# A change to a kernel

A Trainium2 kernel in raw Bass. Each change is traced through the code before it is run; then its result is given, and at the end why.

## The kernel

This version passes the check below. Parts that the changes do not touch are left out, as marked.

~~~python
import math
from contextlib import ExitStack
import numpy as np
import concourse.bass as bass
from concourse import mybir
F32 = mybir.dt.float32
BF16 = mybir.dt.bfloat16
ALU = mybir.AluOpType
ACT = mybir.ActivationFunctionType
AX_X = mybir.AxisListType.X
B, C, T, V = 4, 64, 128, 64
D = 64
PATCH, STRIDE, PAD = 16, 8, 8
# ... lines 14 to 19 left out
S = TOK + TXT
# ... lines 21 to 25 left out
G = SP // NG
# ... lines 27 to 29 left out
DI, DS, DTR, KC = 128, 32, 16, 4
NSEG = B * NG
NRING = 4
DB = 32
NQ = DB // (128 // DS)
NSTEP = DI // (128 // DS) // 2
# ... lines 36 to 48 left out
WEIGHTS = [("Wq", 128), ("Wk", 128), ("Wv", 128), ("Wi", 128), ("Wf", 128), ("Wo", 128), ("Wr", E), ("ebias", 128),
           ("Win", 2 * DI), ("XB", 128), ("XC", 128), ("XD", 128), ("WdtT", DI), ("WoutT", 2 * 128), ("FF1", 128),
           ("FF2", 128), ("wr", 2 * 128), ("w1", 2 * HF), ("w2", 2 * D), ("ident", 128), ("ones", 128),
           ("cmask", HC), ("hmask", 2), ("eyes", DS), ("eyes8", E), ("after", 128), ("order", NT), ("b2row", D), ("brow", E), ("A_log", DS),
# ... lines 53 to 62 left out
def build(nc, x, txt, wdft, wts, wexp, bn, out, dbg=None):
    lay, nw = places(WEIGHTS)
    elay, ne = places(EXPERTS)
    with ExitStack() as ctx:
# ... lines 67 to 69 left out
        def s(name):
            if name not in sems:
                sems[name] = ctx.enter_context(nc.semaphore(name))
            return sems[name]
        PS = ctx.enter_context(nc.psum_tensor("PS", [128, 8, 512], F32))
# ... lines 75 to 85 left out
        Wt = sb("token_weights", [128, PATCH * 128])
# ... lines 87 to 94 left out
        aneg = sb("A_negative", [128, DS])
# ... lines 96 to 102 left out
        Wtok = Wt[:, 0:RH * 128].rearrange("p (r h o) -> p r h o", r=RH, h=2)
# ... lines 104 to 112 left out
        UMc = big[:, NPAIR * D * NC:].rearrange("p (a i c) -> p a i c", a=NPAIR, i=D)
        lagmem = big[:, NPAIR * D * NC:]
        prod = [lagmem[:, i * SP:(i + 1) * SP] for i in range(4)]
        term = [lagmem[:, (4 + i) * SP:(5 + i) * SP] for i in range(2)]
        rows_t = [Wt[:, i * 256:(i + 1) * 256] for i in range(2)]
        spread = [Wt[:, 512 + i * 256:768 + i * 256] for i in range(4)]
        khalf = [Wt[:, 1536 + i * 256:1792 + i * 256].rearrange("p (b h j) -> p b h j", b=2, h=2) for i in range(2)]
        qdiag = [a.rearrange("p a t -> p (a t)").rearrange("p (c b r) -> p c b r", b=2, r=L) for a in (P8, P10)]
        INTER_BANKS = (4, 5, 0, 1, 2, 3)
        CB = 512 // (2 * L)
        IB = -(-(NC - 1) // CB)
        NL = NPAIR * L
        EW = big[:, 0:ne]
        def ew(name, e):
            a = elay[name][0] + e * 128
            return EW[:, a:a + 128]
        def twin(a, i):
            return a.rearrange("p a t -> p (a t)")[:, i * NPAIR * G:(i + 1) * NPAIR * G].rearrange("p (a t) -> p a t", a=NPAIR)
        h1b, h2b, hwb = P2, P3, P4
        gate = P6.rearrange("p a t -> p (a t)")
        lg = gate[:, 0:NT * E].rearrange("p (j e) -> p j e", e=E)
        gmax, gsum = gate[:, 128:128 + NT], gate[:, 160:160 + NT]
        parts = gate[:, 256:256 + NT * 32].rearrange("p (j r) -> p j r", r=32)
        part_bf = [gate[:, 1024 + i * 64:1024 + i * 64 + NT * E // 2].bitcast(BF16).rearrange("p (j e) -> p j e", e=E)
                   for i in range(2)]
        wTb = P5[:, 1, 0:SP // 2].bitcast(BF16)
        wT = P5[:, 0, :]
        pick8 = big[:, ne:ne + E * 64].bitcast(BF16)
        tstart = [min(128 * j, SP - 128) for j in range(NT)]
        def batch_array(i, b):
            return big[:, (4 * i + b) * SP:(4 * i + b + 1) * SP]
        assert 16 * SP <= 2 * NPAIR * D * NC
        B4, C4 = (pool_[:, a:a + 2].rearrange("p s a t -> p (s a t)") for a in (1, 3))
        def b4(seg):
            return B4[:, (seg % B) * SP + (seg // B) * G:(seg % B) * SP + (seg // B + 1) * G]
        def c4(seg):
            return C4[:, (seg % B) * SP + (seg // B) * G:(seg % B) * SP + (seg // B + 1) * G]
        pick = Wt[0:3 * DB, 0:NQ * 64].bitcast(BF16)
        win_tap = Wt[:, NQ * 64:NQ * 64 + KC * DI]
        stack_own = sb("spread_rows", [128, 2, NJ * G])
        stack = [[a.rearrange("p (j t) -> p j t", j=NJ) for a in two]
# ... lines 154 to 160 stand in the diff
        def inputs_to(t):
            return t - t % 4 + order.index(t % 4) + 1
        def own_to(t):
            return t + 1 - (t + 1) // 4
        def high(a):
            return a.bitcast(BF16).rearrange("p (t two) -> p t two", two=2)[:, :, 1]
        diagD = sb("D_diagonal", [128, 128])
        work = pool_[:, 5:9].rearrange("p s a t -> p (s a t)")
        dlo = [P10.rearrange("p a t -> p (a t)")[:, i * G:(i + 1) * G] for i in range(2)]
        def soft(i, k):
            a = (i * 2 + k % 2 if i < 2 else 2 + i) * B * G
# ... lines 172 to 181 stand in the diff
        def at(i, seg):
            a = (4 * i + seg % B) * SP + (seg // B) * G
            return big[:, a:a + G]
        def at_k(i, k):
            return big[:, 4 * i * SP:4 * (i + 1) * SP].rearrange("p (b t) -> p b t", b=B)[:, :, k * G:(k + 1) * G]
        TOK_BANKS = ((0, 1, 2), (3, 6, 7), (4, 5, 6), (7, 0, 1))
        wrow = [(P5, P6)[b // 2][:, b % 2] for b in range(B)]
        hid = [P7, P8, P9, P10]
        RES = big[:, 0:B * NT * D].rearrange("p (b j d) -> p b j d", b=B, j=NT)
        beats = [big[:, 4096 + i * 640:4096 + i * 640 + SP // 2].bitcast(BF16) for i in range(3)]
        later = Wt[:, 0:SP]
        ROWS = [(128, [(b, 4 * i + j) for j in range(4)]) for b in range(B) for i in range(2)] + \
               [(LAST, [(b, NT - 1) for b in range(B)])]
        RANK_BANKS = (3, 6)
        RESID = [(p, j, nj, n) for p in range(NPAIR) for j, nj, n in ((0, 4, 128), (4, 4, 128), (NT - 1, 1, LAST))]
        groups = [(p, k) for p in range(NPAIR) for k in range(NG)]
        NGR = len(groups)
        def cols(k):
            return slice(k * G, (k + 1) * G)
        def half(b):
            return slice(64 * (b % 2), 64 * (b % 2) + 64)
        def block_pieces(b, h):
            b0, b1, b2 = TOK_BANKS[b]
            return [(b0, 1, 0, 7), (b1, 0, 7, 8), (b2, 0, 15, 1)] if h else [(b0, 0, 0, 8), (b1, 0, 8, 8)]
        def chunks(a):
            return a.rearrange("p (c r) -> p c r", r=L)
        def stepper(eng, name):
            n = [0]
            def step(ins):
                n[0] += 1
                ins.then_inc(s(name), 1)
                eng.wait_ge(s(name), n[0])
            return step
        def seq_of(e):
            return e * 128, min(128, SP - e * 128)
        def ln_mean(pe, n, g):
            p, k = groups[g]
            if g >= 2:
                pe.wait_ge(s("ln_centred"), NGR * (n - 1) + g - 1)
            nc.tensor.matmul(PS[:, g % 2, 0:G], w("ones"), H[:, p, cols(k)], start=True, stop=True).then_inc(s("ln_mean"), 1)
        def ln_var(pe, n, g, sq):
# ... lines 223 to 231 left out
        def ln_log(act, n, g, rs):
            p, k = groups[g]
            act.wait_ge(s("ln_var"), NGR * (n - 1) + g + 1)
            nc.scalar.activation(rs[:, p, cols(k)], PS[:, 2 + g % 2, 0:G], ACT.Ln, bias=EPS5, scale=1.0 / D).then_inc(s("ln_ln"), 1)
        def ln_root(act, n, gs, rs):
            act.wait_ge(s("ln_ln"), NGR * (n - 1) + gs[-1] + 1)
            for g in gs:
                p, k = groups[g]
                nc.scalar.activation(rs[:, p, cols(k)], rs[:, p, cols(k)], ACT.Exp, scale=-0.5).then_inc(s("ln_rs"), 1)
        def ln_centre(dve, n, g, xc):
            p, k = groups[g]
            dve.wait_ge(s("ln_mean"), NGR * (n - 1) + g + 1)
            nc.vector.scalar_tensor_tensor(xc[:, p, cols(k)], PS[:, g % 2, 0:G], -1.0 / D, H[:, p, cols(k)],
                                           ALU.mult, ALU.add).then_inc(s("ln_centred"), 1)
# ... lines 246 to 270 left out
        def _(sp):
# ... lines 272 to 293 left out
            for seg in range(NSEG):
# ... lines 295 to 299 left out
                if seg >= 2:
                    sp.wait_ge(s("x_spread"), NSTEP * (seg - 1))
                    sp.wait_ge(s("dt_spread"), NSTEP * (seg - 1))
# ... lines 303 to 317 left out
        def _(pe):
# ... lines 319 to 461 left out
            def both_pairs(bank, weight, data, start, stop):
                for p in range(NPAIR):
                    for b2 in range(2):
                        last = nc.tensor.matmul(PS[half((b2 + p) % 2), bank + p, 0:G], weight[half(b2), 64 * b2:64 * b2 + 64],
# ... lines 466 to 547 left out
            def dt_in(u):
                pe.wait_ge(s("dlo_ev"), u + 1)
                for b2 in range(2):
                    last = nc.tensor.matmul(PS[:, 4 + b2, 0:G], w("WdtT")[DB * b2:DB * b2 + DB], dlo[u % 2][DB * b2:DB * b2 + DB],
                                            start=True, stop=True)
                last.then_inc(s("dt_ps"), 1)
            def c_in(u):
                pe.wait_ge(s("b_ev"), u + 1)
                for b2 in range(2):
                    last = nc.tensor.matmul(PS[:, 6 + b2, 0:G], w("XC"), u_of(u, b2), start=True, stop=True)
                last.then_inc(s("c_ps"), 1)
            conv_in(0)
            gate_in(0)
            for u in range(NPAIR * NG):
                if u + 1 < NPAIR * NG:
                    conv_in(u + 1)
                low_rank(u)
                if u + 1 < NPAIR * NG:
                    gate_in(u + 1)
                b_in(u)
                dt_in(u)
                c_in(u)
            pe.wait_ge(s("pick_ready"), 1)
            pe.wait_ge(s("dt_abs"), NPAIR * NG)
            pe.wait_ge(s("dt_relu"), NPAIR * NG)
            pe.wait_ge(s("c_ev"), NPAIR * NG)
            pe.wait_ge(s("diag_ready"), 1)
            def spread_input(t):
                seg, i = t // NSTEP, t % NSTEP
                if i == 3:
                    pe.wait_ge(s(f"stack_in{seg % 2}"), STACKED * (seg // 2 + 1))
                if t % 4 == 0:
                    pe.wait_ge(s("x_moved"), t // 4 + 1)
                elif t % 4 < 3:
                    pe.wait_ge(s("b_used"), own_to(t - 1))
                elif t > 3:
                    pe.wait_ge(s("b_used"), own_to(t - 5))
                for h in range(2):
                    last = nc.tensor.matmul(PS[:, 2 + h, 0:G], pick[:, (i // 2) * 128:(i // 2 + 1) * 128],
                                            high(stack[seg % 2][1][0:3 * DB, 2 * (i % 2) + h]), start=True, stop=True)
                last.then_inc(s("x_spread"), 1)
# ... lines 589 to 597 stand in the diff
                if seg >= 2:
                    pe.wait_ge(s("ys_ready"), seg - 1)
                nc.tensor.matmul(PS[:, seg % 2, 0:G], diagD[:, :], at(0, seg), start=True, stop=False,
                                 skip_group_check=True)
            def add_y(t):
                seg, i = t // NSTEP, t % NSTEP
                if i == 0:
                    start_y(seg)
                pe.wait_ge(s("hc_ready"), t + 1)
                for h in range(2):
                    r = DB * (2 * (i % 2) + h)
                    last = nc.tensor.matmul(PS[r:r + DB, seg % 2, 0:G], w("ysel")[:, (i // 2) * DB:(i // 2 + 1) * DB],
                                            hcbuf[t % NRING][:, h, :], start=False, stop=(i == NSTEP - 1 and h == 1),
                                            skip_group_check=True)
                last.then_inc(s("y_added"), 1)
            spread_input(3)
            for t in range(NSEG * NSTEP):
                if not shared(t):
                    spread_input(t)
                elif t + 4 < NSEG * NSTEP:
                    spread_input(t + 4)
                spread_step(t)
                if t % 2 == 0 and t >= 4:
                    add_y(t - 4)
                    add_y(t - 3)
            for t in range(NSEG * NSTEP - 4, NSEG * NSTEP):
                add_y(t)
            pe.wait_ge(s("ys_ready"), NSEG)
            for g in range(NGR + 2):
                if g < NGR:
                    p, k = groups[g]
                    if g >= 2:
                        pe.wait_ge(s("mo_ev"), g - 1)
                    for b2 in range(2):
                        last = nc.tensor.matmul(PS[:, g % 2, 0:G], w("WoutT")[:, b2 * 128:(b2 + 1) * 128],
                                                batch_array(3, 2 * p + b2)[:, cols(k)], start=(b2 == 0), stop=(b2 == 1))
                    last.then_inc(s("mo_ps"), 1)
                if 1 <= g <= NGR:
                    p, k = groups[g - 1]
                    pe.wait_ge(s("mo_ev"), g)
                    if g >= 3:
# ... lines 639 to 714 left out
            for b in range(B):
# ... lines 716 to 718 left out
                for j in range(NT):
# ... lines 720 to 727 left out
                    for work, args in steps[j]:
                        work(*args)
# ... lines 730 to 732 left out
        def _(act):
            step = stepper(act, "act_step")
            def f(o, i, fn, **kw):
                return nc.scalar.activation(o, i, fn, **kw)
# ... lines 737 to 740 left out
            def pad(b):
                act.wait_ge(s(f"x_in{b}"), 32)
                for hh in range(2):
                    ins = f(xs[half(hh), b, NP_], xs[64:128, b, NP_ - 1, RH - 1:RH, :].to_broadcast([64, RH, V]), ACT.Copy)
                ins.then_inc(s("x_pad"), 1)
            def shift_block(b):
                act.wait_ge(s("tok_ps"), b + 1)
                for bank, m, n, nm in block_pieces(b, 1 - b % 2):
                    ins = f(shifted[half(b), b // 2, n * V:(n + nm) * V], PS[half(1 - b), bank, m * V:(m + nm) * V], ACT.Copy)
                ins.then_inc(s("tok_shift"), 1)
            def gates(p):
                for k in range(NG):
                    m = p * 3 * NG + k
                    act.wait_ge(s("gates_ps"), m + 1)
                    f(li[:, p, cols(k)], PS[:, 4 + m % 2, 0:G], ACT.Tanh, bias=gbias[:, 0:1], scale=0.1).then_inc(s("gates_ev"), 1)
# ... lines 756 to 760 left out
                if p == NPAIR - 1:
                    act.wait_ge(s("gates_ev"), (p * 3 + 2) * NG)
                    step(f(fs, fs, ACT.Exp, scale=-1.0))
# ... lines 764 to 791 left out
            f(fs, fs, ACT.Exp).then_inc(s("factors"), 1)
            act.wait_ge(s("exponents"), 2)
            f(li, li, ACT.Exp).then_inc(s("factors"), 1)
# ... lines 795 to 798 left out
            step(f(rden, rden, ACT.Ln))
            f(rden, rden, ACT.Exp, scale=-1.0).then_inc(s("rden_ready"), 1)
# ... lines 801 to 803 left out
            for n in range(NL):
# ... lines 805 to 807 left out
                f(chunks(ve[:, p, :])[:, :, L - 1 - lag], chunks(WV[lag % 2][:, p, :])[:, :, L - 1],
                  ACT.Copy).then_inc(s("lag_ve"), 1)
            act.wait_ge(s("lag_sum"), NL - NPAIR)
            act.wait_ge(s("lag_ps"), NL)
            for u in range(NPAIR * NT + 1):
                if u < NPAIR * NT:
# ... lines 814 to 818 left out
                    f(rows_t[u % 2][0:n, :], PS[0:n, 6 + u % 2, 0:256], ACT.Copy).then_inc(s("rows_ev"), 1)
                if u >= 1:
                    p, j = (u - 1) // NT, (u - 1) % NT
                    ncs = seq_of(j)[1] // L
                    for b2 in range(2):
                        y = 2 * (u - 1) + b2
                        act.wait_ge(s("u_mm"), y + 1)
                        for hh in range(2):
                            nch = min(HC, ncs - hh * HC)
                            c0 = 8 * j + hh * HC
                            ins = f(UMc[half(b2), p, :, c0:c0 + nch],
                                    PS[half(hh), y % 4, 0:nch * D].rearrange("q (c i) -> q i c", i=D), ACT.Copy)
                        ins.then_inc(s("u_ev"), 1)
            for p in range(NPAIR):
                for i in range(IB):
                    c0, c1 = 1 + i * CB, min(1 + (i + 1) * CB, NC)
                    act.wait_ge(s("inter_ps"), p * IB + i + 1)
                    for b2 in range(2):
                        ins = f(WV[0][half(b2), p, c0 * L:c1 * L].rearrange("q (c r) -> q c r", r=L),
                                PS[0:64, INTER_BANKS[(p * IB + i) % 6], 0:(c1 - c0) * 2 * L].rearrange("q (c b r) -> q c b r", b=2, r=L)[:, :, b2],
                                ACT.Copy)
# ... lines 840 to 843 left out
            for g, (p, k) in enumerate(groups):
                act.wait_ge(s("msq_ps"), g + 1)
                f(fs[:, p, cols(k)], PS[:, 6 + g % 2, 0:G], ACT.Ln, bias=EPS8, scale=RMS_SCALE / D).then_inc(s("rms_ev"), 1)
            act.wait_ge(s("rms_ev"), NGR)
            for p, k in groups:
                f(fs[:, p, cols(k)], fs[:, p, cols(k)], ACT.Exp, bias=HALF_LN, scale=-0.5).then_inc(s("rms_ready"), 1)
            ln_act(act, 2, P1, P2, P3)
            act.wait_ge(s("logits"), 1)
            f(lg, lg, ACT.Exp).then_inc(s("gate_exp"), 1)
            act.wait_ge(s("bn_ready"), 1)
            act.wait_ge(s("ln_out"), 2 * NGR)
            def hidden1(n):
# ... lines 856 to 859 left out
                f(twin(h1b, n % 2), PS[:, 2:4, 0:G], ACT.Relu, bias=bnb[:, 0, e:e + 1],
                  scale=bns[:, 0, e:e + 1]).then_inc(s("h1_ev"), 1)
            def hidden2(n):
# ... lines 863 to 866 left out
                f(twin(h2b, n % 2), PS[:, 4:6, 0:G], ACT.Relu, bias=bnb[:, 1, e:e + 1],
                  scale=bns[:, 1, e:e + 1]).then_inc(s("h2_ev"), 1)
# ... lines 869 to 873 left out
            f(aneg[:, :], w("A_log"), ACT.Exp).then_inc(s("a_exp"), 1)
# ... lines 875 to 881 left out
                act.wait_ge(s("z_ps"), u + 1)
                f(pair_cols(3, u), PS[:, 2:4, 0:G], ACT.Silu).then_inc(s("z_ev"), 1)
            def left(u):
                act.wait_ge(s("dlo_ps"), u + 1)
                if u >= 2:
                    act.wait_ge(s("dt_ps"), u - 1)
                f(dlo[u % 2][0:2 * DB], PS[0:2 * DB, 4, 0:G], ACT.Copy).then_inc(s("dlo_ev"), 1)
            def magnitude(u):
                p, k = u % NPAIR, u // NPAIR
                act.wait_ge(s("dt_ps"), u + 1)
                if k >= 2:
                    act.wait_ge(s("dt_series"), k - 1)
                f(soft(0, k)[:, 2 * p:2 * p + 2, :], PS[:, 4:6, 0:G], ACT.Abs, bias=col("b_dt")).then_inc(s("dt_abs"), 1)
            def logarithms(k):
                exp_ln_tables()
                act.wait_ge(s("dt_abs"), NPAIR * (k + 1))
                f(soft(0, k), soft(0, k), ACT.Exp, scale=-1.0).then_inc(s("dt_exp"), 1)
                act.wait_ge(s("dt_exp"), k + 1)
                if k:
                    act.wait_ge(s("dt_sum"), k)
                f(soft(2, k), soft(0, k), ACT.Ln, bias=ONE).then_inc(s("dt_log"), 1)
            def square(k):
                act.wait_ge(s("dt_low"), k + 1)
                act.wait_ge(s("dt_log"), k + 1)
                f(soft(0, k), soft(3, k), ACT.Square, bias=SQB, scale=SQS).then_inc(s("dt_square"), 1)
            conv_out(0)
            gate_out(0)
            for u in range(NPAIR * NG):
                if u and u % 2 == 0:
                    logarithms(u // 2 - 1)
                left(u)
                if u + 1 < NPAIR * NG:
                    conv_out(u + 1)
                    gate_out(u + 1)
                magnitude(u)
                if u and u % 2 == 0:
                    square(u // 2 - 1)
            logarithms(NG - 1)
            square(NG - 1)
            def decay(t):
                seg, i = t // NSTEP, t % NSTEP
# ... lines 923 to 930 stand in the diff
                if t >= 4:
                    act.wait_ge(s("bx_ready"), t // 4)
# ... lines 933 to 940 stand in the diff
                    move_input(t + 4)
# ... lines 942 to 947 stand in the diff
                    act.wait_ge(s("mo_ps"), g + 1)
                    f(P1[:, p, cols(k)], PS[:, g % 2, 0:G], ACT.Copy).then_inc(s("mo_ev"), 1)
                if g >= 2:
                    p, k = groups[g - 2]
                    act.wait_ge(s("ff2_ps"), g - 1)
                    f(P4[:, p, cols(k)], PS[:, 4 + g % 2, 0:G], ACT.Sigmoid, bias=col("ff2b")).then_inc(s("ff2_ev"), 1)
            exp_ln_tables()
            ln_act(act, 4, P1, P2, P3)
            def weight_columns(b):
                act.wait_ge(s("wcol_ps"), b + 1)
                f(wcol[:, b, 0:NT - 1], PS[:, 2, b * NT:b * NT + NT - 1], ACT.Copy)
                f(wcol[0:LAST, b, NT - 1:NT], PS[0:LAST, 2, b * NT + NT - 1:b * NT + NT], ACT.Copy).then_inc(s("wcol_ev"), 1)
            for b in range(B):
                for k in range(NG):
                    m = b * NG + k
                    act.wait_ge(s("wrow_ps"), m + 1)
                    f(wrow[b][:, cols(k)], PS[:, m % 2, 0:G], ACT.Identity, bias=col("br")).then_inc(s("wrow_ev"), 1)
                if b:
                    weight_columns(b - 1)
            weight_columns(B - 1)
            def residual_part(i):
                pr, j0, nj, n = RESID[i]
                act.wait_ge(s("resid_ps"), i + 1)
                f(RES[0:n, 2 * pr:2 * pr + 2, j0:j0 + nj, :].rearrange("q b j d -> q j b d"),
                  PS[0:n, i % 2, 0:nj * 128].rearrange("q (j b d) -> q j b d", j=nj, b=2), ACT.Copy).then_inc(s("resid_ev"), 1)
            for b in range(B):
                for y in range(2 * NG):
                    m = b * 2 * NG + y
                    act.wait_ge(s("hid_ps"), m + 1)
                    f(hid[b][:, y // NG, cols(y % NG)], PS[:, 4 + m % 2, 0:G], ACT.Gelu_apprx_tanh,
                      bias=col("b1a" if y < NG else "b1b")).then_inc(s("hid_ready"), 1)
                    if b == 0 and y:
                        residual_part(y - 1)
                if b == 0:
                    residual_part(len(RESID) - 1)
        @block.gpsimd
        def _(pool):
            step = stepper(pool, "pool_step")
            def forward_decays():
                pool.wait_ge(s("ik_ready"), 1)
# ... lines 988 to 990 left out
                step(nc.gpsimd.tensor_copy(dc[:, :, :, 0], fc[:, :, :, 0]))
                for r in range(1, L):
                    step(nc.gpsimd.tensor_tensor(dc[:, :, :, r], dc[:, :, :, r - 1], fc[:, :, :, r], ALU.mult))
                step(nc.gpsimd.tensor_copy(dend[:, :, :], dc[:, :, :, L - 1]))
# ... lines 995 to 997 left out
                lag, p = n // NPAIR, n % NPAIR
                if n >= 4:
                    pool.wait_ge(s("lag_ps"), n - 3)
                nc.gpsimd.tensor_tensor(prod[n % 4][:, 0:NC * (L - lag)].rearrange("p (c r) -> p c r", r=L - lag),
                                        chunks(q_[:, p, :])[:, :, lag:L], chunks(k_[:, p, :])[:, :, 0:L - lag],
                                        ALU.mult).then_inc(s("lag_prod"), 1)
            pool.wait_ge(s("tok_ps"), 4)
            pool.wait_ge(s("qkv_ev"), 2 * NG)
            lag_product(0)
            lag_product(2)
            pool.wait_ge(s("qkv_ev"), 3 * NGR)
            pool.wait_ge(s("exponents"), 2)
            lag_product(1)
            lag_product(3)
            pool.wait_ge(s("factors"), 2)
            nc.gpsimd.tensor_tensor(v_, v_, li, ALU.mult).then_inc(s("iv_ready"), 1)
            for n in range(4, NL):
                lag_product(n)
                if n == NL // 2:
                    forward_decays()
            pool.wait_ge(s("lag_read"), NL)
            pool.wait_ge(s("lag_ve"), NL)
            for p in range(NPAIR):
                step(nc.gpsimd.memset((P8, P10)[p], 0.0))
                for b2 in range(2):
                    ins = nc.gpsimd.tensor_copy(qdiag[p][half(b2), :, b2], chunks(q_[half(b2), p, :]))
                ins.then_inc(s("qdiag_ready"), 1)
                pool.wait_ge(s("qdiag_ready"), p + 1)
            pool.wait_ge(s("states"), NPAIR)
            nc.gpsimd.tensor_copy(pick8.rearrange("p (e m) -> p e m", e=E),
                                  w("eyes8").unsqueeze(2).to_broadcast([128, E, 128])).then_inc(s("experts_zero"), 1)
            pool.wait_ge(s("gated"), NPAIR)
            pool.wait_ge(s("experts_zero"), 1)
            nc.gpsimd.memset(P5, 0.0).then_inc(s("experts_zero"), 1)
            pool.wait_ge(s("u_mm"), 4 * NT)
            pool.wait_ge(s("experts_zero"), 2)
            nc.gpsimd.tensor_copy(pick.rearrange("p (e m) -> p e m", e=DB),
                                  w("eyes")[0:3 * DB].unsqueeze(2).to_broadcast([3 * DB, DB, DS])).then_inc(s("pick_ready"), 1)
            nc.gpsimd.tensor_tensor(win_tap.rearrange("p (j e) -> p j e", j=KC), w("cwrow").rearrange("p (j e) -> p j e", j=KC),
                                    w("Win")[:, 0:DI].unsqueeze(1).to_broadcast([128, KC, DI]), ALU.mult).then_inc(s("win_ready"), 1)
            pool.wait_ge(s("gateT"), 2)
# ... lines 1039 to 1045 stand in the diff
                                        ALU.mult).then_inc(s("hc_ready"), 1)
# ... lines 1047 to 1053 stand in the diff
                if seg % B == 0:
                    pool.wait_ge(s("dt_ready"), seg // B + 1)
                if seg:
                    pool.wait_ge(s(f"stack_in{(seg - 1) % 2}"), STACKED * ((seg - 1) // 2 + 1))
                else:
                    pool.wait_ge(s("xc_ps"), NPAIR * NG)
                    pool.wait_ge(s("z_ps"), NPAIR * NG)
                for a in range(2):
                    nc.gpsimd.tensor_tensor(rest[a][0], at(1 + a, seg), high(at(1 + a, seg)), ALU.subtract).then_inc(s("rest_mid"), 1)
            def split_second(seg):
                pool.wait_ge(s("rest_mid"), 2 * (seg + 1))
                for a in range(2):
                    ins = nc.gpsimd.tensor_tensor(rest[a][1], rest[a][0], high(rest[a][0]), ALU.subtract)
                ins.then_inc(s("rest_ready"), 1)
            split_first(0)
            split_second(0)
            pool.wait_ge(s("dt_ready"), NG)
            pool.wait_ge(s("b_ev"), NPAIR * NG)
            for t in range(NSEG * NSTEP):
                if t % 4 == 0:
                    input_term(t + 3)
                output_term(t)
                if t % NSTEP == 0 and t // NSTEP < NSEG - 1:
                    split_first(t // NSTEP + 1)
                if t % NSTEP == 1 and t // NSTEP < NSEG - 1:
                    split_second(t // NSTEP + 1)
            pool.wait_ge(s("x_spread"), NSTEP * NSEG)
            pool.wait_ge(s("dt_spread"), NSTEP * NSEG)
            nc.gpsimd.memset(later[:, 128:SP], 1.0)
            nc.gpsimd.tensor_copy(later[:, 0:128], w("after")).then_inc(s("later_ready"), 1)
            pool.wait_ge(s("ln_out"), 4 * NGR)
            nc.gpsimd.tensor_tensor(P4, H[:, :, :], P1, ALU.add).then_inc(s("residual"), 1)
        @block.vector
        def _(dve):
            step = stepper(dve, "dve_step")
            tt = nc.vector.tensor_tensor
            stt = nc.vector.scalar_tensor_tensor
            ts = nc.vector.tensor_scalar
            for c_, v in zip((EPS5, EPS8, ONE, HALF_LN, LN_EDGE, SQB),
                             (1e-5, 1e-8 * RMS_SCALE, 1.0, 0.5 * math.log(RMS_SCALE), -math.log1p(EDGE), -0.75 * SQS)):
                nc.vector.memset(c_, v)
# ... lines 1095 to 1098 left out
            for hh in range(2):
                for bank in range(-(-NOG // 4)):
                    o0 = bank * 4 * OG
                    no = min(4 * OG, D - o0)
                    nc.vector.tensor_copy(Wtok[half(hh)].rearrange("p r h o -> p o h r")[:, o0:o0 + no],
                                          PS[half(hh), 4 + bank, 0:no * PATCH].rearrange("p (o h k r) -> p k o h r", h=2, k=2, r=RH)[:, hh]
                                          ).then_inc(s("wtok_sb"), 1)
            def tokens_dve(b):
                dve.wait_ge(s("tok_shift"), b + 1)
                Hp = H[half(b), b // 2, 0:TOK].rearrange("q (v n) -> q n v", n=NP_)
                for bank, m, n, nm in block_pieces(b, b % 2):
                    ins = tt(Hp[:, n:n + nm], PS[half(b), bank, m * V:(m + nm) * V].rearrange("q (n v) -> q n v", v=V),
                             shifted[half(b), b // 2, n * V:(n + nm) * V].rearrange("q (n v) -> q n v", v=V), ALU.add)
# ... lines 1112 to 1114 left out
            step(tt(gbias[:, 0:1], col("bi"), col("ib"), ALU.add))
# ... lines 1116 to 1119 left out
            def qkv(p):
                dve.wait_ge(s("ln_out"), (p + 1) * NG)
                dve.wait_ge(s("ln_var"), (p + 1) * NG)
                for r, (dst, bias, scale) in enumerate(((q_, "bq", 1.0), (k_, "bk", float(D) ** -0.5), (v_, "bv", 1.0))):
                    for k in range(NG):
                        m = (p * 3 + r) * NG + k
                        dve.wait_ge(s("qkv_ps"), m + 1)
                        ts(dst[:, p, cols(k)], PS[:, 6 + m % 2, 0:G], col(bias), scale, ALU.add, ALU.mult).then_inc(s("qkv_ev"), 1)
# ... lines 1128 to 1144 left out
            step(ts(li, li, 10.0, None, ALU.mult))
            dve.wait_ge(s("softplus"), 1)
            step(stt(lf, lf, -1.0, r_, ALU.mult, ALU.subtract))
            for p in range(NPAIR):
                step(nc.vector.tensor_tensor_scan(m_[:, p, :], lf[:, p, :], li[:, p, :], 0.0, ALU.add, ALU.max))
            nc.vector.tensor_copy(fs[:, :, 0:1], lf[:, :, 0:1])
            step(tt(fs[:, :, 1:], lf[:, :, 1:], m_[:, :, 0:SP - 1], ALU.add))
# ... lines 1152 to 1156 left out
            for p in range(NPAIR):
                step(nc.vector.tensor_tensor_scan(n_[:, p, :], fs[:, p, :], ik[:, p, :], 0.0, ALU.mult, ALU.add))
# ... lines 1159 to 1162 left out
            for n in range(NL):
# ... lines 1164 to 1183 left out
                tt(chunks(hr[:, p, :])[:, :, lag:L], chunks(hr[:, p, :])[:, :, lag:L],
                   tm.rearrange("q (c r) -> q c r", r=L - lag), ALU.add).then_inc(s("lag_sum"), 1)
            def state_scan(p):
                dve.wait_ge(s("decay_in"), 64)
                dve.wait_ge(s("u_ev"), 2 * NT * (p + 1))
                nc.vector.tensor_tensor_scan(UM[:, p, :], DBC[:, p, :], UM[:, p, :], 0.0, ALU.mult,
                                             ALU.add).then_inc(s("states"), 1)
# ... lines 1191 to 1210 left out
            for p in range(NPAIR):
                dve.wait_ge(s("inter_moved"), (p + 1) * IB)
                step(tt(WV[0][:, p, L:], WV[0][:, p, L:], dfw[:, p, L:], ALU.mult))
                step(tt(hr[:, p, L:], hr[:, p, L:], WV[0][:, p, L:], ALU.add))
                step(tt(hr[:, p, :], hr[:, p, :], rden[:, p, :], ALU.mult))
                tt(hr[:, p, :], hr[:, p, :], so[:, p, :], ALU.mult).then_inc(s("gated"), 1)
            dve.wait_ge(s("gated"), NPAIR)
            for g, (p, k) in enumerate(groups):
                dve.wait_ge(s("rms_ready"), g + 1)
                step(tt(hr[:, p, cols(k)], hr[:, p, cols(k)], fs[:, p, cols(k)], ALU.mult))
                stt(H[:, p, cols(k)], hr[:, p, cols(k)], col("ns"), H[:, p, cols(k)], ALU.mult, ALU.add
# ... lines 1222 to 1225 left out
            step(nc.vector.reciprocal(bns[:, :, :], bns[:, :, :]))
            step(tt(bns[:, :, :], bns[:, :, :], bnw[:, 2:4, :], ALU.mult))
            step(tt(bnb[:, :, :], bnw[:, 0:2, :], bnw[:, 6:8, :], ALU.subtract))
            step(tt(bnb[:, :, :], bnb[:, :, :], bns[:, :, :], ALU.mult))
            tt(bnb[:, :, :], bnb[:, :, :], bnw[:, 4:6, :], ALU.add).then_inc(s("bn_ready"), 1)
            wide = [128, NT, E]
            step(nc.vector.memset(gate[:, 256:256 + NT * 32], 0.0))
            dve.wait_ge(s("logit_ps"), 1)
            step(stt(lg, PS[:, 4, 0:NT * E].rearrange("q (j e) -> q j e", e=E), 1.0 / B,
                     w("brow").unsqueeze(1).to_broadcast(wide), ALU.mult, ALU.add))
            step(nc.vector.tensor_reduce(gmax, lg, AX_X, ALU.max))
            tt(lg, lg, gmax.unsqueeze(2).to_broadcast(wide), ALU.subtract).then_inc(s("logits"), 1)
            dve.wait_ge(s("gate_exp"), 1)
            step(nc.vector.tensor_reduce(gsum, lg, AX_X, ALU.add))
            step(nc.vector.reciprocal(gsum, gsum))
            step(tt(lg, lg, gsum.unsqueeze(2).to_broadcast(wide), ALU.mult))
            step(nc.vector.tensor_copy(part_bf[0], lg))
            step(tt(lg, lg, part_bf[0], ALU.subtract))
            nc.vector.tensor_copy(parts[:, :, 0:E], part_bf[0])
            step(nc.vector.tensor_copy(part_bf[1], lg))
# ... lines 1246 to 1253 left out
            for n in range(NG * E + 1):
# ... lines 1255 to 1261 left out
                if n and n % E == 0:
                    k = n // E - 1
                    dve.wait_ge(s("l3_ps"), n)
                    tt(H[:, 0, cols(k)], PS[:, 0, 0:G], H[:, 0, cols(k)], ALU.add)
                    for b2 in range(2):
                        ins = tt(H[half(b2), 1, cols(k)], PS[half(1 - b2), 1, 0:G], H[half(b2), 1, cols(k)], ALU.add)
# ... lines 1268 to 1271 left out
            ts(aneg[:, :], aneg[:, :], -1.0, None, ALU.mult).then_inc(s("a_ready"), 1)
# ... lines 1273 to 1278 left out
            def dt_out(u):
                p, k = u % NPAIR, u // NPAIR
                dve.wait_ge(s("dt_ps"), u + 1)
                dve.wait_ge(s("dt_abs"), u + 1)
                if k >= 2:
                    dve.wait_ge(s("dt_large"), k - 1)
                ts(soft(1, k)[:, 2 * p:2 * p + 2, :], PS[:, 4:6, 0:G], col("b_dt_low"), -math.log1p(EDGE),
                   ALU.add, ALU.max).then_inc(s("dt_relu"), 1)
            def c_out(u):
                p, k = u % NPAIR, u // NPAIR
                dve.wait_ge(s("c_ps"), u + 1)
                nc.vector.tensor_copy(C4[:, 2 * p * SP:2 * (p + 1) * SP].rearrange("q (b t) -> q b t", b=2)[:, :, cols(k)],
                                      PS[:, 6:8, 0:G]).then_inc(s("c_ev"), 1)
            def small_part(k):
                dve.wait_ge(s("dt_exp"), k + 1)
                if k:
                    dve.wait_ge(s("dt_series"), k)
                ts(soft(3, k), soft(0, k), EDGE, None, ALU.min).then_inc(s("dt_low"), 1)
            def large_part(k):
                dve.wait_ge(s("dt_log"), k + 1)
                dve.wait_ge(s("dt_relu"), NPAIR * (k + 1))
                stt(soft(2, k), soft(2, k), math.log1p(EDGE), soft(1, k), ALU.max, ALU.add).then_inc(s("dt_large"), 1)
            def steps_out(k):
                dt = at_k(1, k)
                dve.wait_ge(s("dt_square"), k + 1)
                stt(dt, soft(0, k), 0.8125, soft(3, k), ALU.add, ALU.mult).then_inc(s("dt_series"), 1)
                dve.wait_ge(s("dt_series"), k + 1)
                dve.wait_ge(s("dt_large"), k + 1)
                tt(dt, dt, soft(2, k), ALU.add).then_inc(s("dt_sum"), 1)
                dve.wait_ge(s("dt_sum"), k + 1)
                tt(at_k(2, k), dt, at_k(0, k), ALU.mult).then_inc(s("dt_ready"), 1)
            step(ts(col("b_dt_low"), col("b_dt"), -math.log1p(EDGE), None, ALU.add))
            for u in range(NPAIR * NG):
                if u and u % 2 == 0:
                    small_part(u // 2 - 1)
                    large_part(u // 2 - 1)
                if u > 1 and u % 2:
                    steps_out(u // 2 - 1)
                b_out(u)
                dt_out(u)
                c_out(u)
            small_part(NG - 1)
            large_part(NG - 1)
# ... lines 1322 to 1360 stand in the diff
                    p, k = groups[g - 1]
                    dve.wait_ge(s("ff1_ps"), g)
                    ts(P2[:, p, cols(k)], PS[:, 2 + (g - 1) % 2, 0:G], col("ff1b"), None,
                       ALU.add).then_inc(s("ff1_ev"), 1)
                    dve.wait_ge(s("ff1_ev"), g)
                    stt(P3[:, p, cols(k)], P2[:, p, cols(k)], 0.01, P2[:, p, cols(k)],
                        ALU.mult, ALU.max).then_inc(s("ff1_out"), 1)
                if g >= 2:
                    p, k = groups[g - 2]
                    dve.wait_ge(s("ff2_ev"), g - 1)
                    tt(H[:, p, cols(k)], H[:, p, cols(k)], P4[:, p, cols(k)], ALU.add).then_inc(s("mamba_out"), 1)
            dve.wait_ge(s("mamba_out"), NGR)
            dve.wait_ge(s("mo_ev"), NGR)
            dve.wait_ge(s("ff1_ps"), NGR)
            dve.wait_ge(s("ff2_ps"), NGR)
            ln_dve(dve, 4, P1, P3)
            dve.wait_ge(s("ln_out"), 4 * NGR)
            dve.wait_ge(s("later_ready"), 1)
            sel3, lost3 = (a[:, :].rearrange("q (b j) -> q b j", b=B) for a in (sel, lost))
            def select(b):
                dve.wait_ge(s("rank_ps"), NT * (b + 1))
                dve.wait_ge(s("beats_ready"), NT * (b + 1))
                for a, n in ((slice(0, NT - 1), 128), (slice(NT - 1, NT), LAST)):
                    sv = sel3[0:n, b, a]
                    step(tt(sv, PS[0:n, RANK_BANKS[b % 2], a], lost3[0:n, b, a], ALU.subtract))
                    step(tt(sv, sv, w("order")[0:n, a], ALU.is_lt))
                    last = tt(sv, sv, wcol[0:n, b, a], ALU.mult)
                    if n == 128:
                        step(last)
                last.then_inc(s("sel_ready"), 1)
            def rows_of(x_):
                n, members = ROWS[x_]
                b, j = members[0]
                if n == 128:
                    weight, rows = sel3[:, b, j:j + 4], RES[:, b, j:j + 4, :]
                else:
                    weight, rows = sel3[0:n, :, NT - 1], RES[0:n, :, NT - 1, :]
                y = ytmp[0:n, x_ % 2]
                dve.wait_ge(s("rows_out_ps"), x_ + 1)
                step(tt(y, PS[0:n, 2 * ((x_ + 1) % 2), 0:4 * D].rearrange("q (i d) -> q i d", i=4),
                        w("b2row")[0:n, :].unsqueeze(1).to_broadcast([n, 4, D]), ALU.add))
                dve.wait_ge(s("sel_ready"), members[-1][0] + 1)
                step(tt(y, y, weight.unsqueeze(2).to_broadcast([n, 4, D]), ALU.mult))
                dve.wait_ge(s("resid_ev"), len(RESID))
                tt(rows, y, rows, ALU.add).then_inc(s("rows_ready"), 1)
# ... lines 1406 to 1424 left out
def pack(inputs):
# ... lines 1426 to 1444 left out
    xB, xC = xp[DTR:DTR + DS].T, xp[DTR + DS:].T
# ... lines 1446 to 1452 left out
    parts = {
# ... lines 1454 to 1468 left out
        "A_log": f["L1_attn_A_log"].reshape(DI // 4, 4, DS).transpose(1, 2, 0).reshape(128, DI // 4),
        "cwrow": np.tile(f["L1_attn_conv_w"].T.reshape(1, KC * DI), (128, 1)),
        "ysel": (4 * np.arange(NQ)[None, :, None] + (idx // DS)[:, None, None] == np.arange(DB)[None, None, :]).astype(z).reshape(128, NQ * DB),
    }
    two = {"bq": f["L0_attn_bq"], "bk": f["L0_attn_bk"], "bv": f["L0_attn_bv"], "bi": bg[0:D], "bf": bg[D:2 * D],
# ... lines 1474 to 1477 left out
    parts["cols"] = np.concatenate([column(np.concatenate([two[n]] * 2) if n in two else one[n]) for n in COLS], 1)
# ... lines 1479 to 1502 left out
~~~

## The check

Each version is built for the chip and then run in the instruction-level simulator with its race detector on. The run must end, and the outputs must be finite and agree with the reference within bounds. A version can fail by a data race, a semaphore race, a deadlock, NaN or inf, wrong values, a read of memory that it has not written, or a refusal by the build. The simulator fills memory that was never written with NaN and refuses most reads of bytes that still belong to an earlier tile.

## Change 1, to the kernel above

~~~diff
--- before.py
+++ after.py
@@ -154,7 +154,7 @@
                  for two in ((stack_own[:, 0], stack_own[:, 1]),
                              (P1.rearrange("p a t -> p (a t)")[:, 0:NJ * G], P10.rearrange("p a t -> p (a t)")[:, 0:NJ * G]))]
         rest = [[m.rearrange("p a t -> p (a t)")[:, (NJ + i) * G:(NJ + i + 1) * G] for i in range(2)] for m in (P1, P10)]
-        moved = Wt[:, 1024:1024 + 2 * G].rearrange("p (h t) -> p h t", h=2)
+        moved = Wt[:, 512:512 + 2 * G].rearrange("p (h t) -> p h t", h=2)
         order = (3, 0, 1, 2)
         def shared(t):
             return t % 4 == 3
@@ -172,10 +172,18 @@
             return work[:, a:a + B * G].rearrange("p (b t) -> p b t", b=B)
         def pair_of(i, p):
             return big[:, (4 * i + 2 * p) * SP:(4 * i + 2 * p + 2) * SP].rearrange("q (b t) -> q b t", b=2)
-        def ring(i):
-            n = 2 * NRING * G
-            return [work[:, i * n:(i + 1) * n].rearrange("p (c h t) -> p c h t", c=NRING, h=2)[:, c] for c in range(NRING)]
-        hbuf, hcbuf, bx = ring(0), ring(1), ring(2)
+        G1 = G + 1
+        line = [[work[:, (i * NRING + c) * 2 * G1:(i * NRING + c + 1) * 2 * G1] for c in range(NRING)] for i in range(2)]
+        hline, bline = line
+        hbuf, bx = ([a.rearrange("p (h t) -> p h t", h=2)[:, :, 1:] for a in two] for two in line)
+        bfirst = [a.rearrange("p (h t) -> p h t", h=2)[:, :, 0] for a in bline]
+        hc0 = 2 * NRING * 2 * G1
+        hcbuf = [a.rearrange("p (h t) -> p h t", h=2)
+                 for a in [work[:, hc0 + c * 2 * G:hc0 + (c + 1) * 2 * G] for c in range(NRING - 1)] + [Wt[:, 512 + 2 * G:512 + 4 * G]]]
+        def decay_line(t):
+            return PS[:, 4 + 2 * (t % 2):6 + 2 * (t % 2), :].rearrange("p b c -> p (b c)")[:, 512 - G1:512 + G1]
+        def decay_half(t, h):
+            return PS[:, 4 + 2 * (t % 2) + h, (512 - G if h == 0 else 1):(512 if h == 0 else G1)]
         carry = sb("scan_carry", [128, B * DS])
         CARRIED = (NG - 1) * B * NSTEP
         STACKED = 16 * 2 * 3 * NJ
@@ -589,9 +597,9 @@
             def spread_step(t):
                 seg, i = t // NSTEP, t % NSTEP
                 if t >= 2:
-                    pe.wait_ge(s("scanned"), 2 * (t - 1))
+                    pe.wait_ge(s("scanned"), t - 1)
                 for h in range(2):
-                    last = nc.tensor.matmul(PS[:, 4 + 2 * (t % 2) + h, 0:G], pick[:, (i // 2) * 128:(i // 2 + 1) * 128],
+                    last = nc.tensor.matmul(decay_half(t, h), pick[:, (i // 2) * 128:(i // 2 + 1) * 128],
                                             high(stack[seg % 2][0][0:3 * DB, 2 * (i % 2) + h]), start=True, stop=True)
                 last.then_inc(s("dt_spread"), 1)
             def start_y(seg):
@@ -923,8 +931,7 @@
                 act.wait_ge(s("dt_spread"), t + 1)
                 for h in range(2):
                     g = (2 * (i % 2) + h) * NQ + i // 2
-                    bank = 4 + 2 * (t % 2) + h
-                    f(PS[:, bank, 0:G], PS[:, bank, 0:G], ACT.Exp, scale=aneg[:, g:g + 1]).then_inc(s("decay"), 1)
+                    f(decay_half(t, h), decay_half(t, h), ACT.Exp, scale=aneg[:, g:g + 1]).then_inc(s("decay"), 1)
             act.wait_ge(s("a_ready"), 1)
             def move_input(t):
                 act.wait_ge(s("x_spread"), inputs_to(t))
@@ -933,8 +940,13 @@
                 f(moved, PS[:, 2:4, 0:G], ACT.Copy).then_inc(s("x_moved"), 1)
             def carry_on(t):
                 b, i = t // NSTEP % B, t % NSTEP
-                act.wait_ge(s("scanned"), 2 * (t + 1))
+                act.wait_ge(s("scanned"), t + 1)
                 f(carry[:, b * DS + 2 * i:b * DS + 2 * i + 2], hbuf[t % NRING][:, :, G - 1], ACT.Copy).then_inc(s("carried"), 1)
+            def carry_in(t):
+                b, i = t // NSTEP % B, t % NSTEP
+                act.wait_ge(s("carried"), t - B * NSTEP + 1)
+                act.wait_ge(s("scanned"), t - NRING + 1)
+                f(bfirst[t % NRING], carry[:, b * DS + 2 * i:b * DS + 2 * i + 2], ACT.Copy).then_inc(s("carry_put"), 1)
             move_input(3)
             for t in range(NSEG * NSTEP):
                 if shared(t) and t + 4 < NSEG * NSTEP:
@@ -942,6 +954,8 @@
                 decay(t)
                 if 1 <= t <= CARRIED:
                     carry_on(t - 1)
+                if B * NSTEP <= t + 2 < NSEG * NSTEP:
+                    carry_in(t + 2)
             for g in range(NGR + 2):
                 if g < NGR:
                     p, k = groups[g]
@@ -1039,7 +1053,7 @@
             nc.gpsimd.tensor_copy(wT[0:32], wTb[0:32]).then_inc(s("bias_weights"), 1)
             def output_term(t):
                 seg, i = t // NSTEP, t % NSTEP
-                pool.wait_ge(s("scanned"), 2 * (t + 1))
+                pool.wait_ge(s("scanned"), t + 1)
                 if t >= NRING:
                     pool.wait_ge(s("y_added"), t - NRING + 1)
                 nc.gpsimd.tensor_tensor(hcbuf[t % NRING], hbuf[t % NRING], c4(seg).unsqueeze(1).to_broadcast([128, 2, G]),
@@ -1047,7 +1061,7 @@
             def input_term(t):
                 pool.wait_ge(s("x_moved"), t // 4 + 1)
                 if t >= NRING:
-                    pool.wait_ge(s("scanned"), 2 * (t - NRING + 1))
+                    pool.wait_ge(s("scanned"), t - NRING + 1)
                 nc.gpsimd.tensor_tensor(bx[t % NRING], b4(t // NSTEP).unsqueeze(1).to_broadcast([128, 2, G]), moved,
                                         ALU.mult).then_inc(s("bx_ready"), 1)
             def split_first(seg):
@@ -1322,39 +1336,39 @@
             steps_out(NG - 1)
             dve.wait_ge(s("dt_ready"), NG)
             dve.wait_ge(s("b_ev"), NPAIR * NG)
+            for t in range(2):
+                step(nc.vector.memset(decay_line(t)[:, 0:1], 0.0))
+                step(nc.vector.memset(decay_line(t)[:, G1:G1 + 1], 0.0))
+            for c in range(NRING):
+                step(nc.vector.memset(bfirst[c], 0.0))
             def input_term(t):
                 seg = t // NSTEP
                 dve.wait_ge(s("x_spread"), inputs_to(t))
                 tt(bx[t % NRING], b4(seg).unsqueeze(1).to_broadcast([128, 2, G]), PS[:, 2:4, 0:G], ALU.mult).then_inc(s("b_used"), 1)
-            def scan_half(t, h):
-                seg, i = t // NSTEP, t % NSTEP
-                b, k = seg % B, seg // B
-                if h == 0:
-                    if shared(t):
-                        dve.wait_ge(s("bx_ready"), t // 4 + 1)
-                    else:
-                        dve.wait_ge(s("b_used"), own_to(t))
-                    if t >= NRING:
-                        dve.wait_ge(s("hc_ready"), t - NRING + 1)
-                        dve.wait_ge(s("carried"), min(t - NRING + 1, CARRIED))
-                dve.wait_ge(s("decay"), 2 * t + h + 1)
-                a = b * DS + 2 * i + h
-                nc.vector.tensor_tensor_scan(hbuf[t % NRING][:, h, :], PS[:, 4 + 2 * (t % 2) + h, 0:G], bx[t % NRING][:, h, :],
-                                             carry[:, a:a + 1] if k else 0.0, ALU.mult, ALU.add).then_inc(s("scanned"), 1)
+            def scan(t):
+                if shared(t):
+                    dve.wait_ge(s("bx_ready"), t // 4 + 1)
+                else:
+                    dve.wait_ge(s("b_used"), own_to(t))
+                if t >= NRING:
+                    dve.wait_ge(s("hc_ready"), t - NRING + 1)
+                    dve.wait_ge(s("carried"), min(t - NRING + 1, CARRIED))
+                if t >= B * NSTEP:
+                    dve.wait_ge(s("carry_put"), t - B * NSTEP + 1)
+                dve.wait_ge(s("decay"), 2 * t + 2)
+                nc.vector.tensor_tensor_scan(hline[t % NRING], decay_line(t), bline[t % NRING],
+                                             0.0, ALU.mult, ALU.add).then_inc(s("scanned"), 1)
             def finish_y(seg):
                 dve.wait_ge(s("y_added"), NSTEP * (seg + 1))
                 tt(at(3, seg), at(3, seg), PS[:, seg % 2, 0:G], ALU.mult).then_inc(s("ys_ready"), 1)
             for t in range(NSEG * NSTEP):
-                if t:
-                    scan_half(t - 1, 0)
                 if not shared(t):
                     input_term(t)
                 if t:
-                    scan_half(t - 1, 1)
+                    scan(t - 1)
                 if t % NSTEP == 6 and t >= NSTEP:
                     finish_y(t // NSTEP - 1)
-            for h in range(2):
-                scan_half(NSEG * NSTEP - 1, h)
+            scan(NSEG * NSTEP - 1)
             finish_y(NSEG - 1)
             for g in range(NGR + 2):
                 if 1 <= g <= NGR:
~~~

### Trace

**Step 1, the hunks in order.**
- `moved` goes from `Wt` column 1024 to column 512.
- `ring` becomes `hline`/`bline`, eight lines of 2·G1 columns with G1 = G+1. `hbuf`/`bx` are views from column 1 and `bfirst` is column 0. Three `hcbuf` slots stay in `work`; the fourth goes to `Wt[:, 512+2G:512+4G]`. `decay_line`/`decay_half` re-place the decays in banks 4..7.
- PE `spread_step`: new output columns, `scanned` counted once per t.
- ACT `decay`: new columns.
- ACT `carry_on`: new count. New `carry_in` increments `carry_put`, called for t+2.
- Pool `output_term`/`input_term`: new `scanned` counts.
- DVE: memsets into the PSUM gap columns and `bfirst`; two half scans become one `scan(t)`, after `input_term`.

**Step 2, space and shapes.** NQ = 8, NSTEP = 16. `soft` reaches 6·B·G = 24G in `work` (8·SP columns), so 24G fits. The new layout uses 16(G+1) + 6G = 22G+16, which is less. NT = 9 bounds SP by 1152. The value of NG is not printed; with NG = 3, G ≤ 384, so 512+4G ≤ 2048 columns of `Wt`. G1 ≤ 512 keeps 512-G1 nonnegative.

**Step 3, is the `Wt` reuse safe?** `win_tap` occupies 512..1024. ACT first writes `moved` in `move_input(3)` after `x_spread` ≥ 1. That increment rides on PE's `spread_input(3)`, issued after every `conv_in`; matmuls complete in program order, as the Trainium skill's TensorE page states. The printed `Wt` views `spread` and `khalf` belong to the earlier phase, and Pool waits `u_mm` 4·NT before it. `later` is 0:SP = 3G columns, below 512+2G, so it misses `hcbuf[3]`. It covers `moved`, whose last reader is Pool itself. This closes on printed lines, apart from left-out uses.

**Step 4, the fused scan's values.** `decay_line` flattens two banks and takes 512-G1 to 512+G1. Position 0 is column 511-G of the first bank, positions 1..G are columns 512-G..511. Position G1 is column 0 of the second bank, then columns 1..G. `decay_half` writes exactly the two inner runs. With zeros in the gaps, 0·state + `bfirst` restarts each half at its carry. Matmuls with start clear bits, not data, so gap zeros survive `spread_step`. `hbuf[...][:, :, G-1]` is still the last element of each half. One PSUM input and one SBUF input are legal for VectorE, and the skill's advanced page allows one instruction to read several PSUM banks.

**Step 5, carries by hand.** B·NSTEP = 64. At ACT loop t = 62, `carry_in(66-2)` = `carry_in(64)` waits `carried` ≥ 1 and `scanned` ≥ 61; `scan(60)` was the last reader of slot 0. `scan(64)` waits `carry_put` ≥ 1. For NG = 3 the last is loop t = 189: `carry_in(191)` waits `carried` ≥ 128, reached at loop 128, and `scan(191)` waits `carry_put` ≥ 128. The carry slot is rewritten by `carry_on(64)` at loop 65, which waits `scanned` ≥ 65, so it follows `scan(64)` and with it `carry_in(64)`. `bfirst` and `bx` bytes are disjoint. Counts agree.

**Step 6, deadlock?** DVE at trip t does `input_term(t)` and then `scan(t-1)`. PE's `spread_input(t)` needs only `b_used` of t-1, and `spread_step(t)` needs `scanned` ≥ t-1, that is `scan(t-2)`, already issued. `add_y(t-3)` needs `hc_ready` t-2, from `scan(t-3)`. `finish_y` at t = 22 needs `y_added` 16, which PE reaches at its trip 18. `hcbuf` slot reuse keeps its `y_added` wait. No cycle.

**Step 7, are the `bfirst` memsets safe over the old `soft` buffers?** ACT's last use of those is `square`, and `steps_out` waits `dt_square` before the memsets; `step` then waits for each memset. Covered.

**Step 8, do the gap memsets have order against PE and ACT?** DVE issues `step(nc.vector.memset(decay_line(t)[:, 0:1], 0.0))` into bank 4, then bank 5, then 6 and 7, all partitions. They come after `dve.wait_ge(s("dt_ready"), NG)`. `step` increments `dve_step`, which only `eng.wait_ge` on DVE is seen to read.

PE before `spread_step(0)` waits `pick_ready`, `dt_abs`, `dt_relu`, `c_ev`, `diag_ready`, then `stack_in0`, then `x_moved` ≥ 1. Of these, `dt_relu` and `c_ev` come from DVE and finish in the u loop, before `small_part(NG-1)` and `steps_out(NG-1)`. In `spread_step(0)` the guard is `if t >= 2`, so no `scanned` wait applies. `x_moved` comes from ACT, whose `square(NG-1)` needs only `dt_low` and `dt_log`; `move_input(3)` then waits `x_spread`. `stack_in0` is fed by Pool's split of segment 0, which waits `dt_ready` ≥ 1. No printed wait places the memsets before PE.

So PE may write banks 4 and 5 in `spread_step(0)`, and ACT may run `decay(0)` reading and writing them, while DVE is still in `steps_out(NG-1)` or in these memsets. The reverse is not ordered either: DVE waits on no `dt_spread` or `decay` before the memsets. Banks 6 and 7 are different: `spread_step(1)` comes after `spread_input(1)`, which waits `b_used` ≥ 1 from DVE's `input_term(0)`, after the memsets.

**Step 9, does it matter when the bytes differ?** Column 511-G and column 0 of the second bank are outside both halves, so no byte is shared. The skill's PSUM page says that two engines in one bank and quadrant collide even at disjoint columns, and asks for semaphores by bank. The kernel guards this elsewhere: `dt_out` waits `dt_abs` although both only read banks 4 and 5. Values would survive if times do not meet, but the order is absent. The left-out SP lines and the source of `diag_ready` are unseen; a wait there on `dt_ready` would still precede the memsets rather than follow them.

**Step 10, weighing.** Layout, counts, carries and slot reuse hold. The one fault is the unordered DVE memset of banks 4 and 5 against PE's `spread_step(0)` and ACT's `decay(0)`. The forecast is a PSUM bank conflict reported as a data race; the doubt is whether the detector judges disjoint columns in a bank by order or only by actual overlap in time.

Verdict before the run: it fails with a data race (chance of passing: 36 in 100).

### Result

The version failed with a data race.

~~~text
PsumBankConflict: PSUM bank conflict (core 0): DVE WRITE(PS) and the earlier PE WRITE(PS) both use PSUM bank 4, partitions 0-31, and nothing orders them: the earlier instruction is PE instruction #906 and engine DVE is only synchronized with PE instructions through #901.
Prior Instruction I-1867 :  PE Matmult out=[dt.float32@PS_set+2192:[[4096, 128], [1, 368]]] in=[dt.bfloat16@spread_rows_set+1:[[5888, 96], [2, 368]], dt.bfloat16@token_weights_set:[[4096, 96], [1, 128]]] start_tensor_calc=True stop_tensor_calc=True tile_size=(128, 128) tile_position=(0, 0) 
Current Instruction I-8139 : DVE Memset wait:S[b_ev]>=6 out=[dt.float32@PS_set+2191:[[4096, 128], [1, 1]]] mode=Const constant=0  update:S[dve_step]++1
~~~

## Trying a fix

Step 8 found this fault. PE #906, at PS+2192 (4·512+512-368), is the first matmul of `spread_step(0)`; DVE I-8139, at PS+2191, is the first gap memset, ordered only through #901. Disjoint columns still conflict. PE must wait for all four gap memsets.

~~~diff
--- before.py
+++ after.py
@@ -620,4 +620,5 @@
                 last.then_inc(s("y_added"), 1)
             spread_input(3)
+            pe.wait_ge(s("gaps_ready"), 2)
             for t in range(NSEG * NSTEP):
                 if not shared(t):
@@ -1339,5 +1340,6 @@
             for t in range(2):
                 step(nc.vector.memset(decay_line(t)[:, 0:1], 0.0))
-                step(nc.vector.memset(decay_line(t)[:, G1:G1 + 1], 0.0))
+                nc.vector.memset(decay_line(t)[:, G1:G1 + 1], 0.0).then_inc(s("gaps_ready"), 1)
+                dve.wait_ge(s("gaps_ready"), t + 1)
             for c in range(NRING):
                 step(nc.vector.memset(bfirst[c], 0.0))
~~~

Each pair's first memset is waited for through `dve_step` before its second issues, so `gaps_ready` at 2 covers all four. PE then writes banks 4 and 5 after them, and `decay(0)` follows through `dt_spread`. The memsets need nothing from the PE loop, and `spread_input(3)` stays ahead of the wait, so no cycle appears. The patch adds one semaphore. The remaining risk is a hidden fault in the fused scan or the carries, which agree on paper. Chance of passing: 82 in 100.

The patched version passed the check.

The run confirms that ordering the gap memsets before `spread_step(0)` clears the conflict, and the check finds no further fault in the fused scan or carries; the patched version was not run on a chip. The patch cures the fault. "PE must wait for all four gap memsets" is too strong: banks 6 and 7 were already ordered through `b_used`. The wait gives up overlap of `spread_input(0)` with the memsets.

## Why change 1 failed

The rule is the message's, and the Trainium skill's PSUM page agrees: two engines in one bank and quadrant collide even at disjoint columns, with an error status and mostly dropped VectorE writes. Before the change DVE only read the decay banks in this loop, after `decay`, so `spread_step(0)` needed no guard beyond the `dt_abs` and `dt_relu` waits it had. On a chip the collision would occur whenever the two accesses met in time (not run).

The trace in hindsight. The forecast was right. Step 8 decided it: `if t >= 2` leaves `spread_step(0)` with no wait on the memsets of banks 4 and 5. Two side remarks are false. Step 6 says that `spread_input(t)` needs only `b_used`, yet it waits `x_moved` when t % 4 is 0 and `stack_in` when i is 3. Step 3 says that `later` covers `moved`, yet columns 0 to 1103 only overlap columns 512 to 1247. Neither changes a conclusion.

The doubt stated in step 10 is settled: disjoint columns in one bank are reported, and the message's ground is that nothing orders them. Steps 8 and 9 rested partly on the left-out SP lines and the source of `diag_ready`; the result shows these gave no order. The ACT `decay(0)` pair named there was not reported; the patched version orders it through `dt_spread`. The layout, carry and wait counts that steps 2, 4 and 5 rest on recount correctly with G = 368 and NG = 3.

To carry over. When a change adds a small initialising write to a PSUM bank that other engines use, check that semaphores order that write after the other engines' earlier accesses and before their later accesses of the same bank and quadrant, including first trips exempted by a guard such as `if t >= 2`, even when the columns are disjoint.
